# A change to a kernel

A Trainium2 kernel in raw Bass. Each change is traced through the code before it is run; then its result is given, and at the end why.

## The inputs

From the reference program:

~~~python
kernel_name = 'mk_adaln_d1_jaxref_r8_79fd5a'
_drawn_inputs = setup_inputs
def setup_inputs(seed: int=0):
    np.random.seed(seed)
    _w = jnp.asarray
    def _L0_attn_setup():
        import jax, jax.numpy as jnp
        import numpy as np
        B, S, E = (2, 256, 128)
        H, W_SIZE = (16, 128)
        D = E // H
        key = jax.random.key(seed)
        ks = jax.random.split(key, 7)
        std = 1.0 / np.sqrt(E)
        return {'x': jax.random.normal(ks[0], (B, S, E), dtype=jnp.float32), 'Wq': jax.random.normal(ks[1], (E, E), dtype=jnp.float32) * std, 'bq': jax.random.normal(ks[2], (E,), dtype=jnp.float32) * std, 'Wk': jax.random.normal(ks[3], (E, E), dtype=jnp.float32) * std, 'bk': jax.random.normal(ks[4], (E,), dtype=jnp.float32) * std, 'Wv': jax.random.normal(ks[5], (E, E), dtype=jnp.float32) * std, 'bv': jax.random.normal(ks[6], (E,), dtype=jnp.float32) * std}
    _L0_attn_in = _L0_attn_setup()
    def _L0_ffn_setup():
        import jax, jax.numpy as jnp
        import numpy as np
        D_MODEL = 128
        N_EXPERTS = 8
        TOP_K = 2
        FFN_HIDDEN = 4 * D_MODEL
        key = jax.random.key(seed)
        ks = jax.random.split(key, 6)
        def xavier(k, shape):
            fan_in, fan_out = (shape[-2], shape[-1])
            lim = jnp.sqrt(6.0 / (fan_in + fan_out))
            return jax.random.uniform(k, shape, jnp.float32, -lim, lim)
        x = jax.random.normal(ks[0], (4, 256, D_MODEL), jnp.float32)
        w_gate = xavier(ks[1], (N_EXPERTS, D_MODEL))
        W1 = xavier(ks[2], (N_EXPERTS, D_MODEL, FFN_HIDDEN))
        b1 = jnp.zeros((N_EXPERTS, FFN_HIDDEN), jnp.float32)
        W2 = xavier(ks[3], (N_EXPERTS, FFN_HIDDEN, D_MODEL))
        b2 = jnp.zeros((N_EXPERTS, D_MODEL), jnp.float32)
        return {'x': x, 'w_gate': w_gate, 'W1': W1, 'b1': b1, 'W2': W2, 'b2': b2}
    _L0_ffn_in = _L0_ffn_setup()
    _L0_c = _w((lambda *s: np.random.randn(*s).astype(np.float32) * 0.05)(32, 128))
    _L0_wmod = _w((lambda *s: np.random.randn(*s).astype(np.float32) * 0.05)(128, 6 * 128) * 128 ** (-0.5))
    _d = {'L0_attn_x': _L0_attn_in['x'], 'L0_attn_Wq': _L0_attn_in['Wq'], 'L0_attn_bq': _L0_attn_in['bq'], 'L0_attn_Wk': _L0_attn_in['Wk'], 'L0_attn_bk': _L0_attn_in['bk'], 'L0_attn_Wv': _L0_attn_in['Wv'], 'L0_attn_bv': _L0_attn_in['bv'], 'L0_ffn_w_gate': _L0_ffn_in['w_gate'], 'L0_ffn_W1': _L0_ffn_in['W1'], 'L0_ffn_b1': _L0_ffn_in['b1'], 'L0_ffn_W2': _L0_ffn_in['W2'], 'L0_ffn_b2': _L0_ffn_in['b2'], 'L0_c': _L0_c, 'L0_wmod': _L0_wmod}
    _x0 = _d['L0_attn_x']
    _d['L0_attn_x'] = jax.random.normal(jax.random.fold_in(jax.random.key(seed), 1), (32, 256, 128), dtype=_x0.dtype)
    del _x0
    return _d
def setup_inputs(seed=0):
    import zlib
    import numpy as np
    out = dict(_drawn_inputs(seed))
    spreads = {'L0_ffn_b1': (0.0, 0.764), 'L0_ffn_b2': (0.0, 0.611)}
    factors = {'L0_attn_bq': 8.0, 'L0_attn_bk': 8.0, 'L0_attn_bv': 8.0}
    for name, (base, spread) in spreads.items():
        noise = np.random.default_rng([zlib.crc32(name.encode()), seed]).standard_normal(out[name].shape)
        drawn = base * np.exp(spread * noise) if base else spread * noise
        out[name] = jnp.asarray(drawn.astype(out[name].dtype))
    for name, factor in factors.items():
        out[name] = (out[name] * factor).astype(out[name].dtype)
    return out
~~~

## The kernel

This version passes the check below. Parts that the changes do not touch are left out, as marked.

~~~python
from contextlib import ExitStack
import concourse.bass as bass
from concourse import mybir
P = 128
F32 = mybir.dt.float32
F32R = mybir.dt.float32r
BF16 = mybir.dt.bfloat16
I32 = mybir.dt.int32
ALU = mybir.AluOpType
ACT = mybir.ActivationFunctionType
AX_X = mybir.AxisListType.X
NB, S, E = 32, 256, 128
H, D = 16, 8
TOK = NB * S
WINDOW = 128
NBLK = S // WINDOW
HG = 4
GB = H // HG
CB = 2
CG = CB * GB
CT = CB * S
NT = CT // P
CHUNKS = NB // CB
GROUPS = CHUNKS * CG
R = S // H
C = S // R
CQ = C // 4
BODY = 2 * CG
BODIES = GROUPS // BODY
LAG = 15
SLOT = 32
SHIFT = 3 * D
NV = D + 1
EPS = 1e-5
MASKED = -1.0e30
U32 = mybir.dt.uint32
NE, TOPK = 8, 2
HID = 512
HC = HID // P
EXP = 2 * HID + HC + E
ROW = E + 2
TR = 256
REGION = TOK
STEPS = -(-(TOPK * TOK + NE * (TR - 1)) // (4 * TR)) * 4
SU = 4
TAB_STEPS = 20
POOL_SETUP = 31
FIN = 4
DVE_SILU, DVE_WEIGHTS, DVE_MOD, DVE_COLUMNS, DVE_BIAS, DVE_ROWS, DVE_LATE = 3, 13, 15, 19, 48, 54, 56
def after(eng, sem, count):
    if not isinstance(count, int) or count > 0:
        eng.wait_ge(sem, count)
def live(i, n):
    return not isinstance(i, int) or 0 <= i < n
def over_groups(eng, slot):
    for g in range(BODY):
        slot(0, g)
    with eng.Fori(1, BODIES - 1) as it:
        for g in range(BODY):
            slot(it, g)
    for g in range(BODY):
        slot(BODIES - 1, g)
    for g in range(LAG):
        slot(BODIES, g)
NEWTON = 3
RSTD_STEPS = 3 + 3 * NEWTON
def rsqrt_guess(dve, sem, done, out, var, half):
    dve.tensor_scalar(half, var, EPS, None, ALU.add).then_inc(sem, 1)
    dve.wait_ge(sem, done + 1)
    dve.tensor_scalar(out.bitcast(I32), half.bitcast(I32), 1, None, ALU.logical_shift_right).then_inc(sem, 1)
    dve.wait_ge(sem, done + 2)
    dve.tensor_scalar(out.bitcast(I32), out.bitcast(I32), -1.0, float(0x5F3759DF - 2 ** 31), ALU.mult, ALU.add).then_inc(sem, 1)
def rsqrt_newton(dve, sem, done, k, out, half, tmp):
    done = done + 3 + 3 * k
    dve.wait_ge(sem, done)
    dve.tensor_tensor(tmp, out, out, ALU.mult).then_inc(sem, 1)
    dve.wait_ge(sem, done + 1)
    dve.scalar_tensor_tensor(out=tmp, in0=tmp, scalar=0.5, in1=half, op0=ALU.mult, op1=ALU.mult).then_inc(sem, 1)
    dve.wait_ge(sem, done + 2)
    dve.scalar_tensor_tensor(out=out, in0=tmp, scalar=-1.5, in1=out, op0=ALU.add, op1=ALU.mult).then_inc(sem, 1)
def over_steps(eng, step):
    bodies = STEPS // SU
    for u in range(SU):
        step(0, u)
    with eng.Fori(1, bodies - 1) as it:
        for u in range(SU):
            step(it, u)
    for u in range(SU):
        step(bodies - 1, u)
    step(bodies, 0)
def build(nc, x, wq, bq, wk, bk, wv, bv, w_gate, w1, b1, w2, b2, cond, wmod, out):
    with ExitStack() as ctx:
        def sb(name, shape, dt=F32):
            return ctx.enter_context(nc.sbuf_tensor(name, shape, dt))
        def passing(scope, name, shape, dt=F32):
            return scope.enter_context(nc.sbuf_tensor(name, shape, dt))
        def psum(name):
            return ctx.enter_context(nc.psum_tensor(name, [P, 512], F32))
        def sem(name):
            return ctx.enter_context(nc.semaphore(name))
        def dram(name, shape):
            return nc.dram_tensor(name, shape, F32, kind="Internal").ap()
# ... lines 103 to 105 left out
        x_expert = dram("x_expert", [NE * REGION, ROW])
# ... lines 107 to 124 left out
        experts = sb("experts", [P, NE, EXP])
# ... lines 126 to 201 left out
        ones_b = sb("ones_b", [P, P], BF16)
        pad_rows = sb("pad_rows", [P, NBLK, ROW])
        pad_idi = sb("pad_idi", [P, NBLK], I32)
        pad_id = sb("pad_id", [P, NBLK])
        ones_row = sb("ones_row", [1, NE])
        step_idi = sb("step_idi", [1, STEPS], I32)
        step_id = sb("step_id", [1, STEPS])
        with ExitStack() as attention:
            q_pack = passing(attention, "q_pack", [P, CG, S], F32R)
# ... lines 211 to 216 left out
        tiles_sum = sb("tiles_sum", [1, NE])
        past = sb("past", [1, STEPS, NE - 1])
        past_n = sb("past_n", [1, STEPS, NE - 1])
        step_expert = sb("step_expert", [1, STEPS])
        step_base = sb("step_base", [1, STEPS])
        step_lim = sb("step_lim", [1, STEPS])
        last_row = sb("last_row", [1, NE])
        last_more = sb("last_more", [1, NE - 1])
        past_row = sb("past_row", [1, STEPS, NE - 1])
        step_row = sb("step_row", [1, STEPS])
        table = sb("table", [1, 2, STEPS], I32)
        w_ring = sb("w_ring", [P, SU, EXP])
        xs = sb("xs", [P, SU, NBLK, ROW])
        hidT = sb("hidT", [P, 2, HC, TR])
        xsT = sb("xsT", [P, 2, TR])
        dest = sb("dest", [P, SU, NBLK], I32)
        y_sum = sb("y_sum", [P, 2, NBLK, E])
        y_out = sb("y_out", [P, 2, NBLK, E])
        fin_y = sb("fin_y", [P, FIN, TOPK, NT, E])
        fin_x = sb("fin_x", [P, CHUNKS, NT, E])
        fin_gb = sb("fin_gb", [P, FIN, CB, E])
        s_ld = sem("s_ld")
        s_pool0 = sem("s_pool0")
        s_dve0 = sem("s_dve0")
        s_act0 = sem("s_act0")
        s_pe0 = sem("s_pe0")
        s_late = sem("s_late")
        s_bias = sem("s_bias")
        s_mod = sem("s_mod")
# ... lines 246 to 287 left out
        s_ldx = sem("s_ldx")
# ... lines 289 to 317 left out
        s_sc = sem("s_sc")
        s_tab = sem("s_tab")
        s_pad = sem("s_pad")
# ... lines 321 to 328 left out
        s_dest = sem("s_dest")
        s_yout = sem("s_yout")
# ... lines 331 to 337 left out
        NLD = 6
        def hid_bank(r, c):
            bank = (pS1, pS2)[r][c // 2]
            return bank[:, (c % 2) * TR:(c % 2 + 1) * TR]
        def apart(eng, sem, count):
            if not isinstance(count, int):
                count = eng.to_reg(count)
                eng.wait_ge(s_ld, 16 * NLD)
            after(eng, sem, count)
# ... lines 347 to 350 left out
        def rows_of(ap, i, n=1):
            return ap[bass.ds(i, n)]
        @block.sync
        def _(sp):
# ... lines 355 to 360 left out
            def load_x_at(t, par):
                apart(sp, s_xn, NT * (t - 1))
                sp.dma_start(x_in[:, par, :, :].rearrange("p (b k) e -> p b k e", b=CB),
                             rows_of(x_tok, CB * t, CB).rearrange("b p k e -> p b k e")).then_inc(s_x[par], 16)
# ... lines 365 to 372 left out
            def store_v(u):
                apart(sp, s_v, u + 1)
                sp.dma_start(rows_of(v_rows, u).rearrange("o (a p) e -> p (o a) e", p=P),
                             v_tok[:, :, :]).then_inc(s_vst, 16)
            def load_v(u, par):
                apart(sp, s_pv, CG * (u - 1))
                apart(sp, s_mk, CB * (u - 1))
                apart(sp, s_vst, 16 * (u + 1))
                heads = rows_of(v_rows, u).rearrange("o t e -> (o t e)").rearrange(
                    "(h k p d) -> k p h d", k=NBLK, p=P, d=D)
                for k in range(NBLK):
                    sp.dma_start(v_slot[:, par, k, :, :, 0:D].rearrange("p g h d -> p (g h) d"),
                                 heads[k]).then_inc(s_vr, 16)
            def spread_q(u, par):
                apart(sp, s_q, CQ * (u + 1))
                apart(sp, s_s2, CG * HG * (u - 1))
                for h in range(HG):
                    rows = slice(SLOT * h, SLOT * h + SLOT)
                    sp.dma_start(q_diag[rows, par, :, h, :].bitcast(F32),
                                 q_pack[rows, :, :].bitcast(F32)).then_inc(s_qb, 16)
            sp.wait_ge(s_pool0, 10)
            store_v(0)
            load_v(0, 0)
            sp.wait_ge(s_pool0, 6)
            spread_q(0, 0)
            sp.wait_ge(s_dve0, DVE_ROWS)
            sp.dma_start(mod_rows, mod_sb[:, :, :]).then_inc(s_mod, 16)
            sp.wait_ge(s_mod, 16)
            sp.dma_start(experts[:, :, 0:HID], w1.rearrange("x p n -> p x n")).then_inc(s_ldx, 16)
            for e in range(NE):
                sp.dma_start(experts[:, e, HID + HC:2 * HID + HC].rearrange("p (c d) -> p c d", c=HC),
                             w2[e].rearrange("(c p) d -> p c d", p=P)).then_inc(s_ldx, 16)
            sp.dma_start(experts[:, :, 2 * HID + HC:EXP],
                         b2.rearrange("(o x) d -> o x d", o=1).broadcast_to([P, NE, E])).then_inc(s_ldx, 16)
            sp.wait_ge(s_pool0, POOL_SETUP)
            for e in range(NE):
                sp.dma_start(x_expert[e * REGION:e * REGION + TR].rearrange("(a p) w -> p a w", p=P),
                             pad_rows[:, :, :]).then_inc(s_pad, 16)
            def slot(it, g):
                G, T, s = BODY * it + g, 2 * it + g // CG, g % CG
                par = (g // CG) % 2
                if s == 2 and live(T + 2, CHUNKS):
                    load_x_at(T + 2, par)
                if live(G - 1, GROUPS):
                    apart(sp, s_tmcp, G)
                    gp = (g - 1) % BODY
                    for h in range(HG):
                        row = SLOT * h + SHIFT
                        sp.dma_start(
                            q_diag[row:row + 1, gp // CG, gp % CG, h, :].bitcast(F32).rearrange("o (k i) -> o k i", k=NBLK),
                            nshiftT[NBLK * h:NBLK * h + NBLK, (g - 1) % 2, :].bitcast(F32)).then_inc(s_m[(g - 1) % 2], 16)
                if s == 1 and live(T + 1, CHUNKS) and live(T, CHUNKS):
                    store_v(T + 1)
                if s == 4 and live(T + 1, CHUNKS) and live(T, CHUNKS):
                    load_v(T + 1, 1 - par)
                if s == 5 and live(T + 1, CHUNKS) and live(T, CHUNKS):
                    spread_q(T + 1, 1 - par)
                if g % GB == 2 and live(GB * it + g // GB - 2, NB):
                    B = GB * it + g // GB - 2
                    apart(sp, s_h2, B)
                    sp.dma_start(cs_all[:, :, :], rows_of(mod_rows, B)[:, 3:5, :].broadcast_to([P, 2, E])).then_inc(s_cs, 16)
                if g % GB == 1:
                    B = GB * it + g // GB
                    if live(B, NB):
                        apart(sp, s_fin, B - 1)
                        sp.dma_start(x_res[:, B_par(g), :, :],
                                     rows_of(x_tok, B).rearrange("b p k e -> p (b k) e")).then_inc(s_xr[B_par(g)], 16)
                        sp.dma_start(ga_all[:, B_par(g), :],
                                     rows_of(mod_rows, B)[:, 2, :].to_broadcast([P, E])).then_inc(s_xr[B_par(g)], 16)
                    if live(B - 2, NB):
                        apart(sp, s_fin, B - 1)
                        sp.dma_start(rows_of(x_mid_tok, B - 2).rearrange("b p k e -> p (b k) e"),
                                     x_new[:, B_par(g), :, :]).then_inc(s_st[B_par(g)], 16)
            def B_par(g):
                return (g // GB) % 2
# ... lines 448 to 452 left out
            def last_load(t, r):
                for k in range(TOPK):
                    sp.dma_start(fin_y[:, r, k, :, :],
                                 y_token[k * TOK:(k + 1) * TOK].rearrange("(t a p) e -> t p a e", a=NT, p=P)[
                                     bass.ds(t, 1)].rearrange("t p a e -> p (t a) e")).then_inc(s_fl[r], 16)
                sp.dma_start(fin_gb[:, r, :, :], rows_of(mod_rows, CB * t, CB)[:, 5, :].rearrange(
                    "(o b) e -> o b e", o=1).broadcast_to([P, CB, E])).then_inc(s_fl[r], 16)
            def last_store(t):
                apart(sp, s_fc, t + 1)
                sp.dma_start(rows_of(out_tok, CB * t, CB).rearrange("b p k e -> p b k e"),
                             fin_x[:, bass.ds(t, 1), :, :].rearrange("p o (b k) e -> p (o b) k e", b=CB)).then_inc(s_fs, 16)
            def tile_load(it, u):
                st = SU * it + u
                if not live(st, STEPS):
                    return
                row = sp.value_load(table[0:1, 0, bass.ds(st, 1)], min_val=0, max_val=NE * REGION - TR)
                apart(sp, s_yout, NBLK * (st - SU + 1))
                sp.dma_start(xs[:, u, :, :],
                             x_expert[bass.ds(row, TR)].rearrange("(a p) w -> p a w", p=P)).then_inc(s_xs[u], 16)
            for u in range(SU):
                tile_load(0, u)
            for t in range(CHUNKS):
                sp.dma_start(fin_x[:, t, :, :].rearrange("p (b k) e -> p b k e", b=CB),
                             x_mid_tok[CB * t:CB * t + CB].rearrange("b p k e -> p b k e")).then_inc(s_fx, 16)
            with sp.Fori(1, STEPS // SU) as it:
                for u in range(SU):
                    tile_load(it, u)
            sp.wait_ge(s_ysc, 16 * NBLK * STEPS)
            for r in range(FIN):
                last_load(r, r)
# ... lines 483 to 490 left out
        def _(pool):
# ... lines 492 to 519 left out
            pool.memset(ones_row[:, :], 1.0).then_inc(s_pool0, 1)
            pool.memset(pad_rows[:, :, :], 0.0).then_inc(s_pool0, 1)
            pool.iota(expert_idi[:, :], pattern=[[1, NE]], base=0, channel_multiplier=0).then_inc(s_pool0, 1)
            pool.iota(pad_idi[:, :], pattern=[[P, NBLK]], base=0, channel_multiplier=1).then_inc(s_pool0, 1)
            pool.iota(step_idi[:, :], pattern=[[1, STEPS]], base=0, channel_multiplier=0).then_inc(s_pool0, 1)
            pool.wait_ge(s_pool0, 24)
            pool.tensor_copy(pad_id[:, :], pad_idi[:, :]).then_inc(s_pool0, 1)
# ... lines 527 to 529 left out
            for k in range(TOPK):
                pool.tensor_scalar(token_id[:, k, :], pad_id[:, :], float(k * TOK), None, ALU.add).then_inc(s_pool0, 1)
            pool.tensor_scalar(pad_rows[:, :, E], pad_id[:, :], float(TOPK * TOK), None, ALU.add).then_inc(s_pool0, 1)
            pool.tensor_scalar(next_row[:, :], expert_id[:, :], float(REGION), None, ALU.mult).then_inc(s_pool0, 1)
            def slot(it, g):
                G, T, s = BODY * it + g, 2 * it + g // CG, g % CG
                par = (g // CG) % 2
                if live(G - 2, GROUPS):
                    apart(pool, s_exp, HG * (G - 1))
                    pr = probs[:, g % 2, :, :]
                    pool.affine_select(out=pr[:, :, P:2 * P], in_=pr[:, :, P:2 * P], compare_op=ALU.is_ge, fill=0.0,
                                       base=0, pattern=[[0, HG], [-1, P]], channel_multiplier=1).then_inc(s_aff, 1)
                    pool.affine_select(out=pr[:, :, 2 * P:3 * P], in_=pr[:, :, 2 * P:3 * P], compare_op=ALU.is_ge,
                                       fill=0.0, base=-1, pattern=[[0, HG], [1, P]],
                                       channel_multiplier=-1).then_inc(s_aff, 1)
                if g % GB in (1, 2) and live(GB * it + g // GB - 4, NB):
                    B, b = GB * it + g // GB - 4, (g // GB) % 2
                    if isinstance(G, int) and B == 0 and g % GB == 1:
                        pool.wait_ge(s_pad, 16 * NE)
                    if g % GB == 1:
                        apart(pool, s_row, B + 1)
                        apart(pool, s_gate, B + 1)
                        apart(pool, s_dup, B + 1)
                    k = g % GB - 1
                    for e in range(TOPK):
                        pool.indirect_dma_start(x_expert[:, :], bass.IndirectOffsetOnAxis(ap=row_i[:, b, k, e:e + 1], axis=0),
                                                h2_rows[:, b, e, k, :], None).then_inc(s_sc, 16)
                if g % GB == 3 and live(GB * it + g // GB - 1, NB):
                    B = GB * it + g // GB - 1
                    b = (g // GB - 1) % 2
                    apart(pool, s_mkcp, B + 1)
                    apart(pool, s_e, B + 1)
                    for k in range(NBLK):
                        e_k = e_shift[:, b, :].rearrange("p (n k) -> p k n", k=NBLK)[:, k, :]
                        pool.tensor_tensor(o_tmp[:, k, :, :], o_mask[:, b, k, :, :],
                                           e_k.unsqueeze(2).broadcast_to([P, H, NV]), ALU.mult).then_inc(s_f1, 1)
                    apart(pool, s_f1, NBLK * (B + 1))
                    apart(pool, s_tocp, GB * (B + 1))
# ... lines 568 to 570 left out
                if g % GB == 3 and live(GB * it + g // GB - 2, NB):
                    B, b = GB * it + g // GB - 2, (g // GB) % 2
                    apart(pool, s_n2, NBLK * (B + 1))
                    apart(pool, s_cs, 16 * (B + 1))
                    pool.tensor_tensor(h2f[:, :, :], h2f[:, :, :], cs_all[:, 1, :].unsqueeze(1).broadcast_to([P, NBLK, E]),
                                       ALU.mult).then_inc(s_m2, 1)
                    apart(pool, s_m2, B + 1)
                    apart(pool, s_sc, 16 * NBLK * TOPK * (B - 1))
                    pool.tensor_tensor(h2_rows[:, b, 0, :, 0:E], h2f[:, :, :],
                                       cs_all[:, 0, :].unsqueeze(1).broadcast_to([P, NBLK, E]), ALU.add).then_inc(s_h2, 1)
                    apart(pool, s_id, 2 * B)
                    pool.tensor_copy(h2_rows[:, b, :, :, E], token_id[:, :, :]).then_inc(s_id, 1)
                    apart(pool, s_id, 2 * B + 1)
                    pool.tensor_scalar(token_id[:, :, :], token_id[:, :, :], float(S), None, ALU.add).then_inc(s_id, 1)
                if g % GB == 0 and live(GB * it + g // GB - 2, NB):
                    B = GB * it + g // GB - 2
# ... lines 587 to 590 left out
                    pool.tensor_tensor(o_att[:, :, :].rearrange("p k (h d) -> p (k h) d", d=D),
                                       o_rows[:, b, :, :, 0:D].rearrange("p k h d -> p (k h) d"),
                                       rd.unsqueeze(2).broadcast_to([P, NBLK * H, D]), ALU.mult).then_inc(s_f3, 1)
                    apart(pool, s_f3, B + 1)
                    apart(pool, s_xr[b], 32 * (2 * it + (g // GB - 2) // 2 + 1))
                    pool.tensor_tensor(o_att[:, :, :], o_att[:, :, :],
                                       ga_all[:, b, :].unsqueeze(1).broadcast_to([P, NBLK, E]), ALU.mult).then_inc(s_f4, 1)
                    apart(pool, s_f4, B + 1)
                    apart(pool, s_st[b], 16 * (2 * it + (g // GB - 2) // 2))
                    pool.tensor_tensor(x_new[:, b, :, :], o_att[:, :, :], x_res[:, b, :, :], ALU.add).then_inc(s_fin, 1)
            over_groups(pool, slot)
            def scatter_y(it, u):
                st = SU * it + u - 1
                if not live(st, STEPS):
                    return
                apart(pool, s_yout, NBLK * (st + 1))
                apart(pool, s_dest, st + 1)
                apart(pool, s_ysc, 16 * NBLK * st)
                for k in range(NBLK):
                    pool.indirect_dma_start(y_token[:, :], bass.IndirectOffsetOnAxis(ap=dest[:, (u - 1) % SU, k:k + 1], axis=0),
                                            y_out[:, (u - 1) % 2, k, :], None).then_inc(s_ysc, 16)
            over_steps(pool, scatter_y)
        @block.vector
        def _(dve):
            dve0 = [0]
            def step(ins):
                dve0[0] += 1
                ins.then_inc(s_dve0, 1)
                dve.wait_ge(s_dve0, dve0[0])
            def free_step(ins):
                dve0[0] += 1
                ins.then_inc(s_dve0, 1)
# ... lines 623 to 628 left out
            def layer_stats(t, par, n):
                dve.wait_ge(s_x[par], 16 * (n + 1))
                after(dve, s_aggr, NT * t)
                for a in range(NT):
                    dve.bn_stats(stats[:, a, :], x_in[:, par, a, :]).then_inc(s_stats, 1)
            def layer_mean(t):
                apart(dve, s_stats, NT * (t + 1))
                apart(dve, s_off, t)
                for a in range(NT):
                    dve.bn_aggr(mean_var[:, a, :], stats[:, a, :]).then_inc(s_aggr, 1)
            def layer_guess(t):
                dve.wait_ge(s_aggr, NT * (t + 1))
                after(dve, s_xn, NT * t)
                rsqrt_guess(dve, s_rstd, RSTD_STEPS * t, rstd[:, :], mean_var[:, :, 1], half_var[:, :])
            def layer_newton(t, k):
                rsqrt_newton(dve, s_rstd, RSTD_STEPS * t, k, rstd[:, :], half_var[:, :], r_tmp[:, :])
            def layer_offset(t):
                dve.wait_ge(s_rstd, RSTD_STEPS * (t + 1))
                dve.scalar_tensor_tensor(out=mean_off[:, :], in0=mean_var[:, :, 0], scalar=-1.0, in1=rstd[:, :],
                                         op0=ALU.mult, op1=ALU.mult).then_inc(s_off, 1)
            def layer_terms(t, par, n):
                layer_stats(t, par, n)
                layer_mean(t)
                layer_guess(t)
                for k in range(NEWTON):
                    layer_newton(t, k)
                layer_offset(t)
            def values(u):
                dve.wait_ge(s_pB, (CQ + 1) * u + 1)
                after(dve, s_vst, 16 * u)
                dve.tensor_tensor(v_tok[:, :, :], pP[1][:, :].rearrange("p (a e) -> p a e", a=NT),
                                  bv_all[:, :].unsqueeze(1).broadcast_to([P, NT, E]), ALU.add).then_inc(s_v, 1)
            def pack(u, n, i, par):
                if n == 0:
# ... lines 663 to 675 left out
            def batch_stats(B, b):
                dve.wait_ge(s_fin, B + 1)
                after(dve, s_aggr2, NBLK * B)
                for k in range(NBLK):
                    dve.bn_stats(stats2[:, k, :], x_new[:, b, k, :]).then_inc(s_stats2, 1)
            def batch_mean(B):
                apart(dve, s_stats2, NBLK * (B + 1))
                apart(dve, s_off2, B)
                for k in range(NBLK):
                    dve.bn_aggr(mean_var2[:, k, :], stats2[:, k, :]).then_inc(s_aggr2, 1)
            def batch_guess(B):
                dve.wait_ge(s_aggr2, NBLK * (B + 1))
                after(dve, s_n2, NBLK * B)
                rsqrt_guess(dve, s_rstd2, RSTD_STEPS * B, rstd2[:, :], mean_var2[:, :, 1], half_var2[:, :])
            def batch_newton(B, k):
                rsqrt_newton(dve, s_rstd2, RSTD_STEPS * B, k, rstd2[:, :], half_var2[:, :], r_tmp2[:, :])
            def batch_offset(B):
                dve.wait_ge(s_rstd2, RSTD_STEPS * (B + 1))
                dve.scalar_tensor_tensor(out=mean_off2[:, :], in0=mean_var2[:, :, 0], scalar=-1.0, in1=rstd2[:, :],
                                         op0=ALU.mult, op1=ALU.mult).then_inc(s_off2, 1)
            def take_logits(B):
                dve.wait_ge(s_lg, B + 1)
                dve.tensor_copy(logits[:, :, :].rearrange("p k x -> p (k x)"), pO[:, S:S + NBLK * NE]).then_inc(s_lgc, 1)
            def largest(B):
                apart(dve, s_lgc, B + 1)
                for k in range(NBLK):
                    dve.max(top[:, k, :], logits[:, k, :]).then_inc(s_mx, 1)
            def largest_at(B):
                apart(dve, s_mx, NBLK * (B + 1))
                for k in range(NBLK):
                    dve.max_index(top_at[:, k, :], top[:, k, :], logits[:, k, :]).then_inc(s_ix, 1)
                after(dve, s_eg, B)
                dve.tensor_tensor(top_arg[:, :, :], top[:, :, :], top[:, :, 0:1].broadcast_to([P, NBLK, NE]),
                                  ALU.subtract).then_inc(s_ein, 1)
                dve.wait_ge(s_ix, NBLK * (B + 1))
                dve.tensor_copy(top_atf[:, :, :], top_at[:, :, 0:TOPK]).then_inc(s_ixf, 1)
            def mark_chosen(B):
                dve.wait_ge(s_ixf, B + 1)
                for k in range(NBLK):
                    dve.tensor_tensor(chosen[:, k, :, :], expert_id[:, :].unsqueeze(1).broadcast_to([P, TOPK, NE]),
                                      top_atf[:, k, :].unsqueeze(2).broadcast_to([P, TOPK, NE]), ALU.is_equal).then_inc(s_oh, 1)
                dve.wait_ge(s_oh, NBLK * (B + 1))
                dve.tensor_tensor(chosen_b[:, :, :], chosen[:, :, 0, :], chosen[:, :, 1, :], ALU.add).then_inc(s_ch, 1)
            def places(B):
                dve.wait_ge(s_pre, B + 1)
                dve.tensor_tensor(place[:, :, :], pO[:, S:S + NBLK * NE].rearrange("p (k x) -> p k x", k=NBLK),
                                  next_row[:, :].unsqueeze(1).broadcast_to([P, NBLK, NE]), ALU.add).then_inc(s_pos, 1)
                dve.wait_ge(s_pos, 2 * B + 1)
                dve.tensor_tensor(next_row[:, :], pO[:, S + NBLK * NE:S + (NBLK + 1) * NE], next_row[:, :],
                                  ALU.add).then_inc(s_pos, 1)
            def chosen_places(B):
                for k in range(NBLK):
                    dve.tensor_tensor(place_of[:, k, :, :], chosen[:, k, :, :],
                                      place[:, k, :].unsqueeze(1).broadcast_to([P, TOPK, NE]), ALU.mult).then_inc(s_prod, 1)
            def rows_f(B):
                dve.wait_ge(s_prod, NBLK * (B + 1))
                dve.tensor_reduce(row_f[:, :, :].rearrange("p k e -> p (k e)"),
                                  place_of[:, :, :, :].rearrange("p k e x -> p (k e) x"), AX_X, ALU.add).then_inc(s_rowf, 1)
            def rows_i(B, b):
                dve.wait_ge(s_rowf, B + 1)
                dve.tensor_copy(row_i[:, b, :, :], row_f[:, :, :]).then_inc(s_row, 1)
            def gate_sums(B):
                dve.wait_ge(s_eg, B + 1)
                dve.tensor_reduce(gate_sum[:, :], top_exp[:, :, :], AX_X, ALU.add).then_inc(s_gsum, 1)
            def gate_inverse(B):
                dve.wait_ge(s_gsum, B + 1)
                dve.reciprocal(gate_inv[:, :], gate_sum[:, :]).then_inc(s_ginv, 1)
            def gates(B, b):
                dve.wait_ge(s_ginv, B + 1)
                dve.tensor_tensor(h2_rows[:, b, :, :, E + 1].rearrange("p e k -> p k e"), top_exp[:, :, 0:TOPK],
                                  gate_inv[:, :].unsqueeze(2).broadcast_to([P, NBLK, TOPK]), ALU.mult).then_inc(s_gate, 1)
            layer_terms(0, 0, 0)
            dve.wait_ge(s_pe0, 1)
# ... lines 749 to 814 left out
            assert dve0[0] == DVE_LATE
            dve.wait_ge(s_pool0, POOL_SETUP)
            def slot(it, g):
                G, T, s = BODY * it + g, 2 * it + g // CG, g % CG
                par = (g // CG) % 2
                prep = live(T + 1, CHUNKS) and live(T, CHUNKS)
                def maxima(h):
                    dve.wait_ge(s_s1, HG * G + h + 1)
                    dve.tensor_reduce(row_max[:, g % 2, h, :], pS1[h % 2][:, :].rearrange("p (k j) -> p k j", k=NBLK),
                                      AX_X, ALU.max).then_inc(s_red, 1)
# ... lines 825 to 902 left out
            def entry(ins):
                tab[0] += 1
                ins.then_inc(s_tab, 1)
                dve.wait_ge(s_tab, tab[0])
            entry(dve.scalar_tensor_tensor(out=count_f[:, :], in0=expert_id[0:1, :], scalar=-float(REGION),
                                           in1=next_row[0:1, :], op0=ALU.mult, op1=ALU.add))
            entry(dve.tensor_scalar(tiles_i[:, :], count_f[:, :], float(TR - 1), None, ALU.add))
            entry(dve.tensor_scalar(tiles_i[:, :], tiles_i[:, :], TR.bit_length() - 1, None, ALU.logical_shift_right))
            entry(dve.tensor_copy(tiles[:, :], tiles_i[:, :]))
            entry(dve.tensor_tensor_scan(tiles_sum[:, :], ones_row[:, :], tiles[:, :], 0.0, ALU.mult, ALU.add))
            steps_of = step_id[:, :].unsqueeze(2).broadcast_to([1, STEPS, NE - 1])
            entry(dve.tensor_tensor(past[:, :, :], steps_of, tiles_sum[:, 0:NE - 1].unsqueeze(1).broadcast_to(
                [1, STEPS, NE - 1]), ALU.is_ge))
            entry(dve.tensor_tensor(past_n[:, :, :], past[:, :, :], tiles[:, 0:NE - 1].unsqueeze(1).broadcast_to(
                [1, STEPS, NE - 1]), ALU.mult))
            entry(dve.tensor_reduce(step_expert[:, :], past[:, :, :], AX_X, ALU.add))
            entry(dve.tensor_reduce(step_base[:, :], past_n[:, :, :], AX_X, ALU.add))
            entry(dve.tensor_tensor(step_row[:, :], step_id[:, :], step_base[:, :], ALU.subtract))
            entry(dve.tensor_scalar(step_row[:, :], step_row[:, :], float(TR), None, ALU.mult))
            entry(dve.tensor_scalar(last_row[:, :], count_f[:, :], -float(TR), 0.0, ALU.add, ALU.max))
            entry(dve.tensor_tensor(last_more[:, :], last_row[:, 1:NE], last_row[:, 0:NE - 1], ALU.subtract))
            entry(dve.tensor_tensor(past_row[:, :, :], past[:, :, :], last_more[:, :].unsqueeze(1).broadcast_to(
                [1, STEPS, NE - 1]), ALU.mult))
            entry(dve.tensor_reduce(step_lim[:, :], past_row[:, :, :], AX_X, ALU.add))
            entry(dve.tensor_scalar(step_lim[:, :], step_lim[:, :], last_row[:, 0:1], None, ALU.add))
            entry(dve.tensor_tensor(step_row[:, :], step_row[:, :], step_lim[:, :], ALU.min))
            entry(dve.scalar_tensor_tensor(out=step_row[:, :], in0=step_expert[:, :], scalar=float(REGION),
                                           in1=step_row[:, :], op0=ALU.mult, op1=ALU.add))
            entry(dve.tensor_copy(table[:, 0, :], step_row[:, :]))
            entry(dve.tensor_copy(table[:, 1, :], step_expert[:, :]))
            assert tab[0] == TAB_STEPS
            dve.wait_ge(s_pv, GROUPS)
            dve.wait_ge(s_mk, NB)
            dve.wait_ge(s_ldx, 16 * (NE + 2))
            def weights(st, r):
                e = dve.value_load(table[0:1, 1, bass.ds(st, 1)], min_val=0, max_val=NE - 1)
                after(dve, s_y, st - SU + 1)
                after(dve, s_ysum, st - SU + 1)
                dve.tensor_copy(w_ring[:, r, :], experts[:, bass.ds(e, 1), :].rearrange("p o n -> p (o n)")).then_inc(s_w, 1)
            def turned(st, r, x):
                dve.wait_ge(s_xt, st + 1)
                dve.tensor_copy(xsT[:, r, :], pB[:, 0:TR]).then_inc(s_xtc, 1)
                after(dve, s_ysc, 16 * NBLK * (st - SU + 1))
                dve.tensor_copy(dest[:, x, :], xs[:, x, :, E]).then_inc(s_dest, 1)
            weights(0, 0)
            turned(0, 0, 0)
            def expert_step(it, u):
                st = SU * it + u
                if live(st + 1, STEPS):
                    weights(st + 1, (u + 1) % SU)
                    turned(st + 1, (u + 1) % 2, (u + 1) % SU)
                if live(st - 1, STEPS):
                    r = (u - 1) % 2
                    dve.wait_ge(s_y, st)
                    after(dve, s_yout, NBLK * (st - 2))
                    dve.tensor_tensor(y_sum[:, r, :, :], pO[:, 0:NBLK * E].rearrange("p (k e) -> p k e", k=NBLK),
                                      w_ring[:, (u - 1) % SU, 2 * HID + HC:EXP].unsqueeze(1).broadcast_to([P, NBLK, E]),
                                      ALU.add).then_inc(s_ysum, 1)
            over_steps(dve, expert_step)
            dve.wait_ge(s_fx, 16 * CHUNKS)
            def last_sum(t, r, n):
                dve.wait_ge(s_fl[r], 16 * (TOPK + 1) * (n + 1))
                y = fin_y[:, r, 0, :, :]
                dve.tensor_tensor(y, y, fin_y[:, r, 1, :, :], ALU.add).then_inc(s_fa, 1)
                dve.wait_ge(s_fa, t + 1)
                y_b = y.rearrange("p (b k) e -> p b k e", b=CB)
                dve.tensor_tensor(y_b, y_b, fin_gb[:, r, :, :].unsqueeze(2).broadcast_to([P, CB, NBLK, E]),
                                  ALU.mult).then_inc(s_fb, 1)
                dve.wait_ge(s_fb, t + 1)
                x_t = fin_x[:, bass.ds(t, 1), :, :].rearrange("p o a e -> p (o a) e")
                dve.tensor_tensor(x_t, x_t, y, ALU.add).then_inc(s_fc, 1)
# ... lines 974 to 977 left out
        def _(act):
            act.wait_ge(s_ld, 16 * NLD)
            act.activation(c_exp[:, :], c_in[:, :], ACT.Exp, scale=-1.0).then_inc(s_act0, 1)
            def modulate(u):
                act.wait_ge(s_pA, (CQ + 1) * u + 1)
                after(act, s_pB, (CQ + 1) * u)
                for b in range(CB):
                    act.activation(hT[:, b * S:(b + 1) * S], pP[0][:, b * S:(b + 1) * S], ACT.Identity,
                                   scale=scaleT[:, 0, bass.ds(CB * u + b, 1)],
                                   bias=shiftT[:, 0, bass.ds(CB * u + b, 1)]).then_inc(s_hT, 1)
            def round_piece(u, n, i):
                act.wait_ge(s_pB if n else s_pA, (CQ + 1) * u + 2 + i)
                act.activation(rounded[:, n, :, :].rearrange("p c n -> p (c n)"), pP[n][:, :],
                               ACT.Copy).then_inc(s_rk if n else s_rq, 1)
            def normalise(t, par):
                act.wait_ge(s_off, t + 1)
                after(act, s_pA, (CQ + 1) * (t - 1) + 1)
                for a in range(NT):
                    act.activation(xn[:, a, :], x_in[:, par, a, :], ACT.Identity, scale=rstd[:, a:a + 1],
                                   bias=mean_off[:, a:a + 1]).then_inc(s_xn, 1)
# ... lines 998 to 1004 left out
            def slot(it, g):
# ... lines 1006 to 1012 left out
                def exponentials(h):
                    act.wait_ge(s_s2, HG * (G - 2) + h + 1)
                    if h == 0:
                        after(act, s_pv, G - 3)
                    act.activation(probs[:, g % 2, h, :], pS2[h % 2][:, :], ACT.Exp).then_inc(s_exp, 1)
# ... lines 1018 to 1053 left out
                if j == 3 and live(B - 2, NB):
                    act.wait_ge(s_off2, B - 1)
                    after(act, s_h2, B - 2)
                    for k in range(NBLK):
                        act.activation(h2f[:, k, :], x_new[:, b, k, :], ACT.Identity, scale=rstd2[:, k:k + 1],
                                       bias=mean_off2[:, k:k + 1]).then_inc(s_n2, 1)
                if s == 6 and live(T + 2, CHUNKS):
# ... lines 1061 to 1071 left out
            def expert_step(it, u):
                st = SU * it + u
                r = u % 2
                if live(st, STEPS):
                    for c in range(HC):
                        act.wait_ge(s_hid, HC * st + (c // 2 + 1) * 2)
                        if c == 0:
                            after(act, s_y, st - 1)
                        act.activation(hidT[:, r, c, :], hid_bank(r, c), ACT.Gelu,
                                       bias=w_ring[:, u, HID + c:HID + c + 1]).then_inc(s_gelu, 1)
                if live(st - 1, STEPS):
                    q = (u - 1) % 2
                    act.wait_ge(s_ysum, st)
                    after(act, s_ysc, 16 * NBLK * (st - 2))
                    for k in range(NBLK):
                        act.activation(y_out[:, q, k, :], y_sum[:, q, k, :], ACT.Copy,
                                       scale=xs[:, (u - 1) % SU, k, E + 1:E + 2]).then_inc(s_yout, 1)
            over_steps(act, expert_step)
        @block.tensor
        def _(pe):
            pe.wait_ge(s_pool0, 4)
            pe.wait_ge(s_dve0, DVE_SILU)
            for n in range(3):
                pe.transpose(pP[0][:, n * P:(n + 1) * P], w_nat[:, n, :], ident[:, :])
            pe.transpose(pP[0][:, 3 * P:4 * P], c_in[:, :], ident[:, :]).then_inc(s_pe0, 1)
            pe.wait_ge(s_dve0, DVE_WEIGHTS)
            for half in range(2):
                pe.matmul(pP[half][0:NB, 0:3 * E], siluT[:, :], wmod_sb[:, 3 * half:3 * half + 3, :].rearrange("k m e -> k (m e)"),
                          start=True, stop=True)
# ... lines 1101 to 1106 left out
            def tokens(u):
                pe.wait_ge(s_xn, NT * (u + 1))
                after(pe, s_q, CQ * u)
                for a in range(NT):
                    last = pe.transpose(pP[0][:, a * P:(a + 1) * P], xn[:, a, :], ident[:, :])
                last.then_inc(s_pA, 1)
            def values(u):
                pe.wait_ge(s_hT, CB * (u + 1))
                after(pe, s_k, CQ * u)
                for a in range(NT):
                    last = pe.matmul(pP[1][:, a * P:(a + 1) * P], hT[:, a * P:(a + 1) * P], wvT[:, :], start=True, stop=True)
                last.then_inc(s_pB, 1)
# ... lines 1119 to 1142 left out
            pe.transpose(pP[0][:, 0:NE * HC], b1_rows[:, :], ident[0:NE * HC, 0:NE * HC])
            pe.transpose(pP[0][:, NE * HC:NE * HC + NE], wg_rows[:, :], ident[0:NE, 0:NE]).then_inc(s_pe0, 1)
            pe.wait_ge(s_dve0, DVE_LATE)
            pe.wait_ge(s_pool0, 17)
            def slot(it, g):
# ... lines 1148 to 1151 left out
                def scores(h):
                    if s == 0 and h == 0:
                        pe.wait_ge(s_qb, 16 * HG * (T + 1))
                        pe.wait_ge(s_k, CQ * (T + 1))
                    after(pe, s_red, HG * G + h - 1)
                    for k in range(NBLK):
                        pe.matmul(pS1[h % 2][:, k * S:(k + 1) * S], q_diag[:, par, s, h, k * P:(k + 1) * P],
                                  k_pack[:, par, s, :], start=True, stop=False, skip_group_check=True)
                        o = k * S + (1 - k) * P
                        last = pe.matmul(pS1[h % 2][:, o:o + P], identb[:, :], neg[:, k, :], start=False, stop=True,
                                         skip_group_check=True)
                    last.then_inc(s_s1, 1)
                def shifted_scores(h):
                    g2 = (g - 2) % BODY
                    if h == 0:
                        pe.wait_ge(s_m[g % 2], 16 * HG * (BODY // 2 * it + (g - 2) // 2 + 1))
                    after(pe, s_exp, HG * (G - 2) + h - 1)
                    for k in range(NBLK):
                        last = pe.matmul(pS2[h % 2][:, k * S:(k + 1) * S], k_pack[:, g2 // CG, g2 % CG, k * P:(k + 1) * P],
                                         q_diag[:, g2 // CG, g2 % CG, h, :], start=True, stop=True)
                    last.then_inc(s_s2, 1)
# ... lines 1173 to 1266 left out
            def turn(st, r, n):
                pe.wait_ge(s_xs[r], 16 * (n + 1))
                after(pe, s_xtc, st)
                for k in range(NBLK):
                    last = pe.transpose(pB[:, k * P:(k + 1) * P], xs[:, r, k, 0:E], ident[:, :])
                last.then_inc(s_xt, 1)
            turn(0, 0, 0)
            def expert_step(it, u):
                st = SU * it + u
                r = u % 2
                def hidden(c):
                    if c == 0:
                        pe.wait_ge(s_w, st + 1)
                        pe.wait_ge(s_xtc, st + 1)
                        after(pe, s_gelu, HC * (st - 1))
                    pe.matmul(hid_bank(r, c), w_ring[:, u, c * P:(c + 1) * P], xsT[:, r, :],
                              start=True, stop=True).then_inc(s_hid, 1)
                if live(st, STEPS):
                    hidden(0)
                    hidden(1)
                if live(st + 1, STEPS):
                    turn(st + 1, (u + 1) % SU, it + (u + 1) // SU)
                if live(st, STEPS):
                    hidden(2)
                    hidden(3)
                if live(st - 1, STEPS):
                    q = (u - 1) % 2
                    pe.wait_ge(s_gelu, HC * st)
                    after(pe, s_ysum, st - 1)
                    for k in range(NBLK):
                        for c in range(HC):
                            w = w_ring[:, (u - 1) % SU, HID + HC + c * E:HID + HC + (c + 1) * E]
                            last = pe.matmul(pO[:, k * E:(k + 1) * E], hidT[:, q, c, k * P:(k + 1) * P], w,
                                             start=(c == 0), stop=(c == HC - 1))
                    last.then_inc(s_y, 1)
            over_steps(pe, expert_step)
_INS = ["L0_attn_x", "L0_attn_Wq", "L0_attn_bq", "L0_attn_Wk", "L0_attn_bk", "L0_attn_Wv", "L0_attn_bv",
        "L0_ffn_w_gate", "L0_ffn_W1", "L0_ffn_b1", "L0_ffn_W2", "L0_ffn_b2", "L0_c", "L0_wmod"]
_OUTS = [((NB, S, E), "float32")]
def kernel(**inputs):
# ... lines 1307 to 1312 left out
    for name in _INS:
        a = _np.ascontiguousarray(inputs[name])
        arrays[f"in_{name}_dram"] = a
        args.append(nc.dram_tensor(f"in_{name}_dram", a.shape, _mybir.dt.from_np(a.dtype), kind="ExternalInput").ap())
    for i, (shape, dtype) in enumerate(_OUTS):
        dt = _mybir.dt.from_np(_np.dtype(dtype))
        args.append(nc.dram_tensor(f"out_{i}_dram", shape, dt, kind="ExternalOutput").ap())
# ... lines 1320 to 1323 left out
~~~

## The check

Each version is built for the chip and then run in the instruction-level simulator with its race detector on. The run must end, and the outputs must be finite and agree with the reference within bounds. A version can fail by a data race, a semaphore race, a deadlock, NaN or inf, wrong values, a read of memory that it has not written, or a refusal by the build. The simulator fills memory that was never written with NaN and refuses most reads of bytes that still belong to an earlier tile.

## Change 1, to the kernel above

~~~diff
--- before.py
+++ after.py
@@ -230,6 +230,7 @@
         hidT = sb("hidT", [P, 2, HC, TR])
         xsT = sb("xsT", [P, 2, TR])
         dest = sb("dest", [P, SU, NBLK], I32)
+        row_gate = sb("row_gate", [P, SU, NBLK])
         y_sum = sb("y_sum", [P, 2, NBLK, E])
         y_out = sb("y_out", [P, 2, NBLK, E])
         fin_y = sb("fin_y", [P, FIN, TOPK, NT, E])
@@ -398,21 +399,22 @@
             sp.wait_ge(s_dve0, DVE_ROWS)
             sp.dma_start(mod_rows, mod_sb[:, :, :]).then_inc(s_mod, 16)
             sp.wait_ge(s_mod, 16)
-            sp.dma_start(experts[:, :, 0:HID], w1.rearrange("x p n -> p x n")).then_inc(s_ldx, 16)
-            for e in range(NE):
+            sp.wait_ge(s_pool0, POOL_SETUP)
+            def late_load(e):
+                sp.dma_start(x_expert[e * REGION:e * REGION + TR].rearrange("(a p) w -> p a w", p=P),
+                             pad_rows[:, :, :]).then_inc(s_pad, 16)
+                sp.dma_start(experts[:, e, 0:HID], w1[e]).then_inc(s_ldx, 16)
                 sp.dma_start(experts[:, e, HID + HC:2 * HID + HC].rearrange("p (c d) -> p c d", c=HC),
                              w2[e].rearrange("(c p) d -> p c d", p=P)).then_inc(s_ldx, 16)
-            sp.dma_start(experts[:, :, 2 * HID + HC:EXP],
-                         b2.rearrange("(o x) d -> o x d", o=1).broadcast_to([P, NE, E])).then_inc(s_ldx, 16)
-            sp.wait_ge(s_pool0, POOL_SETUP)
-            for e in range(NE):
-                sp.dma_start(x_expert[e * REGION:e * REGION + TR].rearrange("(a p) w -> p a w", p=P),
-                             pad_rows[:, :, :]).then_inc(s_pad, 16)
+                sp.dma_start(experts[:, e, 2 * HID + HC:EXP],
+                             b2[e].rearrange("(o d) -> o d", o=1).broadcast_to([P, E])).then_inc(s_ldx, 16)
             def slot(it, g):
                 G, T, s = BODY * it + g, 2 * it + g // CG, g % CG
                 par = (g // CG) % 2
                 if s == 2 and live(T + 2, CHUNKS):
                     load_x_at(T + 2, par)
+                if isinstance(it, int) and it == 0 and g >= BODY - NE:
+                    late_load(g - (BODY - NE))
                 if live(G - 1, GROUPS):
                     apart(sp, s_tmcp, G)
                     gp = (g - 1) % BODY
@@ -466,7 +468,7 @@
                 if not live(st, STEPS):
                     return
                 row = sp.value_load(table[0:1, 0, bass.ds(st, 1)], min_val=0, max_val=NE * REGION - TR)
-                apart(sp, s_yout, NBLK * (st - SU + 1))
+                apart(sp, s_dest, 2 * (st - SU + 1))
                 sp.dma_start(xs[:, u, :, :],
                              x_expert[bass.ds(row, TR)].rearrange("(a p) w -> p a w", p=P)).then_inc(s_xs[u], 16)
             for u in range(SU):
@@ -604,7 +606,7 @@
                 if not live(st, STEPS):
                     return
                 apart(pool, s_yout, NBLK * (st + 1))
-                apart(pool, s_dest, st + 1)
+                apart(pool, s_dest, 2 * st + 2)
                 apart(pool, s_ysc, 16 * NBLK * st)
                 for k in range(NBLK):
                     pool.indirect_dma_start(y_token[:, :], bass.IndirectOffsetOnAxis(ap=dest[:, (u - 1) % SU, k:k + 1], axis=0),
@@ -933,7 +935,7 @@
             assert tab[0] == TAB_STEPS
             dve.wait_ge(s_pv, GROUPS)
             dve.wait_ge(s_mk, NB)
-            dve.wait_ge(s_ldx, 16 * (NE + 2))
+            dve.wait_ge(s_ldx, 16 * 3 * NE)
             def weights(st, r):
                 e = dve.value_load(table[0:1, 1, bass.ds(st, 1)], min_val=0, max_val=NE - 1)
                 after(dve, s_y, st - SU + 1)
@@ -944,13 +946,16 @@
                 dve.tensor_copy(xsT[:, r, :], pB[:, 0:TR]).then_inc(s_xtc, 1)
                 after(dve, s_ysc, 16 * NBLK * (st - SU + 1))
                 dve.tensor_copy(dest[:, x, :], xs[:, x, :, E]).then_inc(s_dest, 1)
+                dve.tensor_copy(row_gate[:, x, :], xs[:, x, :, E + 1]).then_inc(s_dest, 1)
             weights(0, 0)
+            weights(1, 1)
             turned(0, 0, 0)
             def expert_step(it, u):
                 st = SU * it + u
                 if live(st + 1, STEPS):
-                    weights(st + 1, (u + 1) % SU)
                     turned(st + 1, (u + 1) % 2, (u + 1) % SU)
+                if live(st + 2, STEPS):
+                    weights(st + 2, (u + 2) % SU)
                 if live(st - 1, STEPS):
                     r = (u - 1) % 2
                     dve.wait_ge(s_y, st)
@@ -1085,7 +1090,7 @@
                     after(act, s_ysc, 16 * NBLK * (st - 2))
                     for k in range(NBLK):
                         act.activation(y_out[:, q, k, :], y_sum[:, q, k, :], ACT.Copy,
-                                       scale=xs[:, (u - 1) % SU, k, E + 1:E + 2]).then_inc(s_yout, 1)
+                                       scale=row_gate[:, (u - 1) % SU, k:k + 1]).then_inc(s_yout, 1)
             over_steps(act, expert_step)
         @block.tensor
         def _(pe):
~~~

### Trace

1. Hunks in order.
 - New SBUF buffer `row_gate` [P, 4, 2] F32, 32 bytes per partition.
 - Sync prologue: the w1, w2, b2 and pad DMAs become `late_load(e)`, four DMAs per expert, on `s_pad` and `s_ldx`. The `s_pool0` wait moves up.
 - Sync `slot`: `late_load` runs for `it == 0`, `g >= BODY - NE`.
 - `tile_load`: the reuse wait on `xs` goes from `s_yout` to `s_dest`, 2*(st-3).
 - `scatter_y`: the `s_dest` threshold goes from st+1 to 2*st+2.
 - DVE: the `s_ldx` wait goes from 160 to 384.
 - `turned`: a second copy fills `row_gate` and increments `s_dest`.
 - `weights` runs two steps ahead, after `turned` in `expert_step`.
 - ACT: `scale` reads `row_gate` instead of `xs`.

2. Counts of `late_load`. H=16 and HG=4 give GB=4, CG=8, BODY=16. With NE=8, `g` runs 8..15 and e runs 0..7. `over_groups` calls `slot(0, g)` once with an integer 0. Fori trips have a register `it`, and the last calls have 7 or 8, so each expert is loaded once. `s_ldx` receives 8 × 3 × 16 = 384, matching `16 * 3 * NE`. The old sum was 1+8+1 = 10 DMAs, matching NE+2. `s_pad` still ends at 128.

3. Shapes. `experts[:, e, 0:HID]` is [128, 512], as is `w1[e]`. `b2[e]` is [128], viewed as [1, 128] and broadcast to [128, 128], matching 2*HID+HC:EXP (1028:1156). The bias columns 512:516 are untouched by these loads, so they cannot overwrite the columns which another path fills. `experts` and `pad_rows` belong to `ctx`, outside the attention scope, so a late DMA finds no other tile there.

4. Are pads still ahead of the scatters into `x_expert`? The pool wait is `if isinstance(G, int) and B == 0 and g % GB == 1`. With it=0, B is at most 3-4 = -1. B=0 comes at it=1, g=1, where `it` is a Fori register and G is not an integer. So this printed `s_pad` wait is never emitted, in either version. What remains: at G=17 pool first runs `apart(pool, s_exp, HG * (G - 1))`, 64, which needs the exponentials of group 15. Those need `shifted_scores` of group 15, which waits on `s_m[1]`, whose DMAs sync issues in slot 16. Sync issued `late_load(7)` in slot 15. So every pad is issued before a DMA that pool transitively awaits. The Trainium skill's DMA page denies that this proves completion: completion is not FIFO per issuing engine. The hazard is real on paper.

5. Is that hazard newly made? Before, the pads were also issued on the sync queue ahead of those `s_m` DMAs, with no printed wait on their completion; the chain has the same form. What shrinks is the distance in time: formerly the whole of groups 0..16, now from sync slot 15 until pool slot 17. In between are a shift DMA round trip, PE, exponentials and the pool's work, against about 264 KB of pad. No overlap is forced. Another wait on `s_pad` may lie in left-out lines (DVE 749-814, sync 448-452, among others); one in a prologue would hang now, but none is visible. This stays the main doubt.

6. Sync progress. `late_load` waits on nothing; it only adds DMAs before `apart(sp, s_tmcp, G)`. The wait on `POOL_SETUP` stood before the slots already, so no new cycle forms.

7. `xs` reuse. For st=4, sync waits for `s_dest` ≥ 2: both copies of step 0. For st=40, the wait is 74, steps 0..36; for st=71, it is 136, steps 0..67. STEPS is 18*4 = 72. Readers of the slot are now the PE transpose, the `dest` copy and the `row_gate` copy. The copies follow `dve.wait_ge(s_xt, st + 1)`, so the transpose is finished too. ACT's old read is gone. For `s_xs[u]`, PE passed its previous wait before `s_xt`, so the next increment is ordered after it.

8. `scatter_y`: step st needs both increments of `turned(st)`, 2*st+2. At st=0 that is 2, at st=71 it is 144, the final total. All increments come from DVE in order.

9. `row_gate` write after read. `turned(st)` waits for `s_ysc` ≥ 32*(st-3), so scatters through st-4 have landed. Each waited for `s_yout` of its step, so ACT has read `row_gate` in that slot. At st=4, 32 covers step 0. The new copy sits after that wait, so reuse is ordered.

10. `row_gate` read after write. ACT at its step st reads slot (u-1)%4 after `s_ysum` ≥ st. The copy for step st-1 is in `turned(st-1)`, issued by DVE at expert step st-2 (the prologue for step 0). The y_sum add of st-1 comes at expert step st, later on the same engine. Does its increment imply that the copy ended? The Trainium skill's VectorE pages describe a drain between operations and its TensorE page calls DVE strict FIFO; the increment fires at completion of the later instruction. Its warning about stale data concerns a consecutive same-engine read, and here `turned(st)` and other instructions lie between and the reader is cross-engine behind a semaphore. The bytes are there under the right name. The operand `row_gate[:, x, k:k + 1]` is a [P, 1] F32 SBUF scale, legal for ACT.

11. `weights` ahead by two. Calls: 0 and 1 in the prologue, then st+2 for st=0..69, 72 in all. Slot (u+2)%4 matches (st+2)%4, and `s_w` increments stay in step order. `weights(st+2)` needs `s_y` ≥ st-1 and `s_ysum` ≥ st-1. Slot reader st-2 is PE's hidden and y matmuls, the DVE bias add and ACT's gelu bias; `s_y` and `s_ysum` name the y matmuls and the add, the hidden matmuls come earlier on PE, and gelu precedes y. DVE satisfied both at expert step st-1, so the wait does not block. The latest register trip is it=16, u=3, st=67, loading 69, within the table.

12. `weights(1, 1)` before `turned(0)`: does it touch attention bytes still in use? `w_ring` follows buffers summing to about 8 KB after the scope closes, so slot 1 may cover left-out attention tensors. It follows `dve.wait_ge(s_pv, GROUPS)` and `s_mk` NB, the same gates as slot 0. PE matmuls complete in program order, so all score and PV reads are over. The tensors' names are left out; the printed waits cover the PE readers.

13. Deadlock in the pipeline. DVE step st waits in `turned(st+1)` for PE `turn(st+1)`. PE first needs `s_w` ≥ st+1 (now supplied two steps earlier) and `s_xtc` ≥ st+1 (previous DVE step). `turn(st+1)` needs the tile loaded after `s_dest` 2*(st-2), from `turned(st-3)`. The `s_ysc` wait 32*(st-2) needs scatter st-3, thus y_out st-3, whose y_sum is at DVE step st-2. All lie in the past; at st=70 the same holds.

14. Weighing. The expert pipeline closes on every count, and space grows by 32 bytes. The riskiest new access is the later pad write, ordered only by queue position before the `s_m` DMAs behind `apart(pool, s_exp, HG * (G - 1))`, as it was before. Next is ACT's read of `row_gate`, closed by `act.wait_ge(s_ysum, st)`. The forecast is a pass, with a data race on `x_expert` as the runner-up.

Verdict before the run: it passes the check (chance of passing: 77 in 100).

### Result

The version failed with a data race.

~~~text
RaceCondition: Single-core race (core 0)
WRITE(x_expert) without proper synchronization with prior op WRITE(x_expert) that updates s_pad to 128, but this WRITE only waited on s_pad >= 112. Both are SDMA packets (numbered per (queue, engine) ring, over the whole run, in the order their producers registered them): prior is packets on HWDGE queue of SP (qSPDynamicHW) engines 0,1,2,3,4,5,6,7,8,9,10,11,12,13,14,15 (#136 on engine 0); current is packet #0 on SWDGE queue 0 (qPoolDynamic) engine 4: different DMA queues, and nothing but a waited semaphore orders packets across queues. Remedy: wait the earlier DMA's semaphore before issuing th [cut]
Prior Instruction I-227 :  SP DMACopy out=[dt.float32@x_expert_set+7454720:[[130, 128], [16640, 2], [1, 130]]] in=[dt.float32@pad_rows_set:[[260, 128], [130, 2], [1, 130]]] queue=qSPDynamicHW mode=Copy oob_is_err=True cce_op=AluOpType.bypass single_packet=False ant_dge_precooked=True  update:S[s_pad]+=16
Current Instruction I-1294 :  PL DMACopy out=[dt.float32@x_expert_set:[[130, 65536], [1, 130]]] in=[dt.float32@h2_rows_set:[[1040, 128], [1, 130]], dt.int32@row_i_set:[[8, 128], [1, 1]], R[Pool_last_index_1292]] queue=qPoolDynamic mode=Copy oob_is_err=True cce_op=AluOpType.bypass single_packet=False ant_dge_precooked=False  update:S[s_sc]+=16
~~~

## Trying a fix

Step 4 found this fault: the guarded `pool.wait_ge(s_pad, 16 * NE)` is never emitted. I-227 is the pad write of `late_load(7)`, 7454720 = 7 * 8192 * 130 + 256 * 0, bringing `s_pad` to 128; I-1294, the scatter, is sure only of 112. The wait must be emitted before the scatters.

~~~diff
--- before.py
+++ after.py
@@ -547,5 +547,5 @@
                 if g % GB in (1, 2) and live(GB * it + g // GB - 4, NB):
                     B, b = GB * it + g // GB - 4, (g // GB) % 2
-                    if isinstance(G, int) and B == 0 and g % GB == 1:
+                    if g % GB == 1:
                         pool.wait_ge(s_pad, 16 * NE)
                     if g % GB == 1:
~~~

The wait for 128 now precedes the first scatter, at `it` = 1, `g` = 1, and repeats harmlessly, since `s_pad` stays at 128. Sync issues all eight pads by slot 15 without needing pool slot 17, so no cycle forms. No space is added. The remaining risk is a hidden second fault, chiefly ACT's read of `row_gate`, ordered only through the later `s_ysum` increment. Chance of passing: 82 in 100.

The patched version passed the check.

The run confirms that a real wait for all eight pads before the first scatter closes the race; it was not run on a chip. The patch cures the fault and keeps every part of the change. Repeats after the first wait are redundant. "ordered only through the later `s_ysum` increment" is false while `st` < `STEPS`: ACT's earlier `s_hid` wait also follows that copy, through PE's `s_xtc` wait.

## Why change 1 failed

By the Trainium skill's DMA page, a semaphore increment lands only after every earlier write from that SDMA engine. Before the change, later full-width sync DMAs that the pool waits for covered all eight pads, such as slot 14's `cs_all` load, waited for in slot 15. Now `late_load(7)` follows that load. On a chip too, a late pad could overwrite a scattered row of expert 7; that is not run.

The trace in hindsight. Step 4 found the dead wait and the missing completion order. Step 5 then set it aside: "the chain has the same form". It assumed that the old order rested on the same `s_m` chain. The engine width of each DMA and the other sync DMAs that the pool waits for were not checked.

`apart(pool, s_cs, 16 * (B + 1))` in slot 15, paired with the `cs_all` load in slot 14, covers seven pads and not the eighth; that this is where the message's count comes from is inferred. By the page's k rule, the `s_m` DMAs, whose slowest dimension is 2, use two engines, so they do not cover the rest. Step 5's appeal to time and to a possible wait elsewhere closes nothing, and step 14's "as it was before" is false for the same reason.

Step 5's "about 264 KB of pad" is also wrong. One pad is 256·130·4 = 133,120 bytes, and all eight are 1,064,960. The patched version passed, so no second fault showed in the expert pipeline.

To carry over. When DMAs move later on a queue and their own wait is never emitted, list which later DMAs the consumer really waits for, on how many engines each runs, and whether each is still issued after the moved ones.
